# Split first load of the final combine stage, and a one-slot shift of the second layernorm chain in the attention schedule

A Trainium2 kernel in raw Bass, reviewed for correctness before it was run.

## The reference

~~~python
import numpy as np
import jax
import jax.numpy as jnp
def _softmax(x, axis=-1):
    return jax.nn.softmax(x, axis=axis)
def _gelu(x):
    return jax.nn.gelu(x, approximate=True)
def _silu(x):
    return jax.nn.silu(x)
def _sigmoid(x):
    return jax.nn.sigmoid(x)
def _layernorm(x, axis=-1, eps=1e-05):
    m = jnp.mean(x, axis=axis, keepdims=True)
    v = jnp.var(x, axis=axis, keepdims=True)
    return (x - m) / jnp.sqrt(v + eps)
def _scatter_add(tgt, idx, src, axis=0):
    return tgt.at[idx].add(src)
def _segment_sum(src, seg, n):
    return jax.ops.segment_sum(src, seg, n)
kernel_name = 'mk_sandwich_d1_jaxref_r4_72d827'
def setup_inputs(seed: int=0):
    np.random.seed(seed)
    _w = jnp.asarray
    def _L0_attn_setup():
        import jax, jax.numpy as jnp
        import numpy as np
        D_MODEL = 256
        NUM_HEADS = 16
        D_H = D_MODEL // NUM_HEADS
        BATCH, SEQ = (4, 512)
        key = jax.random.key(seed)
        kx, kq, kk, kv, ko = jax.random.split(key, 5)
        sigma = (2.0 / (D_MODEL + D_MODEL)) ** 0.5
        def trunc(k):
            return jax.random.truncated_normal(k, -3.0, 3.0, (D_MODEL, D_MODEL), dtype=jnp.float32) * sigma
        return {'x': jax.random.normal(kx, (BATCH, SEQ, D_MODEL), dtype=jnp.float32), 'Wq': trunc(kq), 'Wk': trunc(kk), 'Wv': trunc(kv), 'Wo': trunc(ko)}
    _L0_attn_in = _L0_attn_setup()
    def _L0_ffn_setup():
        import jax, jax.numpy as jnp
        import numpy as np
        ALPHA = 1.702
        LIMIT = 7.0
        TOP_K = 2
        key = jax.random.key(seed)
        ks = jax.random.split(key, 4)
        B, S, H, E, I = (2, 256, 256, 8, 512)
        return {'hidden_states': jax.random.normal(ks[0], (B, S, H), jnp.float32), 'router_weight': jax.random.normal(ks[1], (E, H), jnp.float32), 'router_bias': jnp.zeros((E,), jnp.float32), 'gate_up_proj': jax.random.normal(ks[2], (E, H, 2 * I), jnp.float32) * 0.02, 'gate_up_bias': jnp.zeros((E, 2 * I), jnp.float32), 'down_proj': jax.random.normal(ks[3], (E, I, H), jnp.float32) * 0.02, 'down_bias': jnp.zeros((E, H), jnp.float32)}
    _L0_ffn_in = _L0_ffn_setup()
    _d = {'L0_attn_x': _L0_attn_in['x'], 'L0_attn_Wq': _L0_attn_in['Wq'], 'L0_attn_Wk': _L0_attn_in['Wk'], 'L0_attn_Wv': _L0_attn_in['Wv'], 'L0_attn_Wo': _L0_attn_in['Wo'], 'L0_ffn_router_weight': _L0_ffn_in['router_weight'], 'L0_ffn_router_bias': _L0_ffn_in['router_bias'], 'L0_ffn_gate_up_proj': _L0_ffn_in['gate_up_proj'], 'L0_ffn_gate_up_bias': _L0_ffn_in['gate_up_bias'], 'L0_ffn_down_proj': _L0_ffn_in['down_proj'], 'L0_ffn_down_bias': _L0_ffn_in['down_bias']}
    _x0 = _d['L0_attn_x']
    _d['L0_attn_x'] = jax.random.normal(jax.random.fold_in(jax.random.key(seed), 1), (8, 1024, 256), dtype=_x0.dtype)
    del _x0
    return _d
def reference(L0_attn_x, L0_attn_Wq, L0_attn_Wk, L0_attn_Wv, L0_attn_Wo, L0_ffn_router_weight, L0_ffn_router_bias, L0_ffn_gate_up_proj, L0_ffn_gate_up_bias, L0_ffn_down_proj, L0_ffn_down_bias):
    def _L0_attn_ref(x, Wq, Wk, Wv, Wo):
        import jax, jax.numpy as jnp
        import numpy as np
        D_MODEL = 256
        NUM_HEADS = 16
        D_H = D_MODEL // NUM_HEADS
        BATCH, SEQ = (4, 512)
        B, S, D = x.shape
        H, Dh = (NUM_HEADS, D_H)
        q = jnp.einsum('oi,bsi->bso', Wq, x)
        k = jnp.einsum('oi,bsi->bso', Wk, x)
        v = jnp.einsum('oi,bsi->bso', Wv, x)
        q = q.reshape(B, S, H, Dh).transpose(0, 2, 1, 3)
        k = k.reshape(B, S, H, Dh).transpose(0, 2, 1, 3)
        v = v.reshape(B, S, H, Dh).transpose(0, 2, 1, 3)
        scale = 1.0 / jnp.sqrt(jnp.asarray(Dh, dtype=x.dtype))
        score = jnp.einsum('bhnd,bhmd->bhnm', q, k) * scale
        causal = jnp.tril(jnp.ones((S, S), dtype=bool))
        score = jnp.where(causal, score, -jnp.inf)
        attn = jax.nn.softmax(score, axis=-1)
        out = jnp.einsum('bhnm,bhmd->bhnd', attn, v)
        out = out.transpose(0, 2, 1, 3).reshape(B, S, D)
        return jnp.einsum('oi,bsi->bso', Wo, out)
    def _L0_ffn_ref(hidden_states, router_weight, router_bias, gate_up_proj, gate_up_bias, down_proj, down_bias):
        import jax, jax.numpy as jnp
        import numpy as np
        ALPHA = 1.702
        LIMIT = 7.0
        TOP_K = 2
        B, S, H = hidden_states.shape
        E, _, two_I = gate_up_proj.shape
        I = two_I // 2
        flat = hidden_states.reshape(B * S, H)
        logits = flat @ router_weight.T + router_bias
        scores = jax.nn.softmax(logits, axis=-1)
        topk_w, topk_idx = jax.lax.top_k(scores, TOP_K)
        gu = jnp.einsum('th,ehn->ten', flat, gate_up_proj) + gate_up_bias
        gate = jnp.minimum(gu[..., :I], LIMIT)
        up = jnp.clip(gu[..., I:], -LIMIT, LIMIT)
        glu = gate * jax.nn.sigmoid(gate * ALPHA)
        act = (up + 1.0) * glu
        down = jnp.einsum('tei,eih->teh', act, down_proj) + down_bias
        gathered = jnp.take_along_axis(down, topk_idx[:, :, None], axis=1)
        out = (gathered * topk_w[:, :, None]).sum(axis=1)
        return out.reshape(B, S, H)
    x = L0_attn_x
    x = x + _layernorm(_L0_attn_ref(_layernorm(x, axis=-1), L0_attn_Wq, L0_attn_Wk, L0_attn_Wv, L0_attn_Wo), axis=-1)
    x = x + _layernorm(_L0_ffn_ref(_layernorm(x, axis=-1), L0_ffn_router_weight, L0_ffn_router_bias, L0_ffn_gate_up_proj, L0_ffn_gate_up_bias, L0_ffn_down_proj, L0_ffn_down_bias), axis=-1)
    return x
_drawn_inputs = setup_inputs
def setup_inputs(seed=0):
    import zlib
    import numpy as np
    out = dict(_drawn_inputs(seed))
    spreads = {'L0_ffn_router_bias': (0.0, 0.486),
     'L0_ffn_gate_up_bias': (0.0, 0.1),
     'L0_ffn_down_bias': (0.0, 0.1)}
    factors = {}
    for name, (base, spread) in spreads.items():
        noise = np.random.default_rng([zlib.crc32(name.encode()), seed]).standard_normal(out[name].shape)
        drawn = base * np.exp(spread * noise) if base else spread * noise
        out[name] = jnp.asarray(drawn.astype(out[name].dtype))
    for name, factor in factors.items():
        out[name] = (out[name] * factor).astype(out[name].dtype)
    return out
~~~

## The kernel before

This version passed the check below.

Parts that the change does not touch are left out, as marked.

~~~python
from contextlib import ExitStack
import concourse.bass as bass
from concourse import mybir
ALU = mybir.AluOpType
ACT = mybir.ActivationFunctionType
AX = mybir.AxisListType
F32 = mybir.dt.float32
BF16 = mybir.dt.bfloat16
I32 = mybir.dt.int32
U32 = mybir.dt.uint32
P = 128
QUAD = 32
B, S, D = 8, 1024, 256
T = B * S
H, DH = 16, 16
KT = D // P
HALF = 512
NB = HALF // P
SB = S // P
PARTS = 3
E, I = 8, 512
TOPK = 2
KI = I // P
EPS = 1e-5
SCALE = DH ** -0.5
ALPHA, LIMIT = 1.702, 7.0
MASKED = -1.0e30
ROWS = 6 * DH
ROWS_M = ROWS + 2
ROW = D + 5
REGION = T + P
TILES = T * TOPK // P + E - 1
DUMMY = E * REGION
SPARE = 14
ENTRIES = TILES + 6
RX, WX = 4, 4
BESIDE = 47
ENDING = 4
class Marks:
# ... lines 40 to 44 left out
    def wait(self, engine):
        engine.wait_ge(self.sem, self.start + self.n)
def due(starts, offset, slot):
    return [n for n, start in enumerate(starts) if start + offset == slot]
def combine_stage(sem, acc, x1, x1_in, out, free, small):
    STEPS, SHARED = 2 * B, 2 * B - 3
    LOADED = [range(0, 1), range(1, 2)] + [range(n, n + 2) for n in range(2, STEPS, 2)]
    halves = [part.rearrange("p (s c d) -> p s c d", c=NB, d=D) for part in free]
    stats = small[:, 0:384].rearrange("p (s c d) -> p s c d", s=STEPS, c=NB)
    mv = small[:, 384:512].rearrange("p (s c d) -> p s c d", s=STEPS, c=NB)
    std, rstd, shift = (small[:, at:at + 64].rearrange("p (s c) -> p s c", s=STEPS) for at in (512, 576, 640))
    pad = small[:, 704:705]
    def moe_of(n, steps=1):
        at = n % (STEPS // 2)
        both = halves[n // (STEPS // 2)]
        return both[:, at] if steps == 1 else both[:, at:at + steps]
    moe_in = [sem(f"e_moe_in{k}") for k in range(len(LOADED))]
    out_done = sem("e_out")
    stats_ready, mv_ready, std_ready, rstd_ready, shift_ready, normed_ready, added, added_last = (sem("e_" + n) for n in (
        "stats_ready", "mv_ready", "std_ready", "rstd_ready", "shift_ready", "normed_ready", "added", "added_last"))
    acc_v = acc[P:].rearrange("(p s c) d -> p s c d", p=P, s=STEPS)
    out_v = out.rearrange("b t d -> (b t) d").rearrange("(p s c) d -> s p c d", p=P, s=STEPS)
    def on_sync(sp):
        for k, steps in enumerate(LOADED):
            sp.dma_start(moe_of(steps.start, len(steps)), acc_v[:, steps.start] if len(steps) == 1 else acc_v[:, steps.start:steps.stop]).then_inc(moe_in[k], 16)
        for n in range(STEPS):
            if n < SHARED:
                sp.wait_ge(added, n + 1)
            else:
                sp.wait_ge(added_last, n - SHARED + 1)
            sp.dma_start(out_v[n], moe_of(n)).then_inc(out_done, 16)
        sp.wait_ge(out_done, STEPS * 16)
    def on_gpsimd(pool):
        pool.wait_ge(x1_in, T // P * 16)
        for n in range(SHARED):
            pool.wait_ge(normed_ready, n + 1)
            pool.tensor_tensor(moe_of(n), moe_of(n), x1[:, n * NB:(n + 1) * NB], ALU.add).then_inc(added, 1)
    def on_scalar(act):
        act.preload_act_table(ACT.Sqrt)
        def root(n):
            act.wait_ge(mv_ready, n + 1)
            act.activation(std[:, n], mv[:, n, :, 1], ACT.Sqrt, bias=EPS).then_inc(std_ready, 1)
        def normalise(n):
            act.wait_ge(shift_ready, n + 1)
            for c in range(NB):
                last = act.activation(moe_of(n)[:, c], moe_of(n)[:, c], ACT.Identity, scale=rstd[:, n, c:c + 1], bias=shift[:, n, c:c + 1])
            last.then_inc(normed_ready, 1)
        root(0)
        for n in range(1, STEPS):
            root(n)
            normalise(n - 1)
        normalise(STEPS - 1)
    def on_vector(dve):
        def moments(n):
            dve.wait_ge(moe_in[[n in steps for steps in LOADED].index(True)], 16)
            for c in range(NB):
                last = dve.bn_stats(stats[:, n, c], moe_of(n)[:, c])
            last.then_inc(stats_ready, 1)
            dve.wait_ge(stats_ready, n + 1)
            dve.memset(pad, 0.0)
            for c in range(NB):
                last = dve.bn_aggr(mv[:, n, c], stats[:, n, c])
            last.then_inc(mv_ready, 1)
        def scales(n):
            dve.wait_ge(std_ready, n + 1)
            dve.reciprocal(rstd[:, n], std[:, n]).then_inc(rstd_ready, 1)
            dve.wait_ge(rstd_ready, n + 1)
            dve.scalar_tensor_tensor(shift[:, n], mv[:, n, :, 0], -1.0, rstd[:, n], ALU.mult, ALU.mult).then_inc(shift_ready, 1)
        moments(0)
        for n in range(1, STEPS):
            moments(n)
            scales(n - 1)
        scales(STEPS - 1)
        dve.wait_ge(x1_in, T // P * 16)
        for n in range(SHARED, STEPS):
            dve.wait_ge(normed_ready, n + 1)
            dve.tensor_tensor(moe_of(n), moe_of(n), x1[:, n * NB:(n + 1) * NB], ALU.add).then_inc(added_last, 1)
    return on_sync, on_gpsimd, on_scalar, on_vector
def attention_layer(nc, x, wq_t, wk_t, wv_t, wo_t, router_t, router_bias, qk_parts, v_aug, o_t, rden, x1, xs, acc, consts, ident_b, after,
                    constants_in, kept, expert_weights, w_dn_in, biases_in, gate_up, arena, x1_all, x1_in, load_x1, out):
    HEADS, QUADS = B * H, B * H // 4
    SETS, AHEAD = 3, 6
    MAXC = [(i, k0, min(HALF, (i + 1) * P - k0)) for i in range(SB) for k0 in range(0, (i + 1) * P, HALF)]
    EXPC = [(j, q0 := max(j * P, bank * HALF), (bank + 1) * HALF - q0)
            for bank in range(2) for j in range(SB) if j * P < (bank + 1) * HALF]
    NM, NE = len(MAXC), len(EXPC)
    FIRST = sum(q0 < HALF for j, q0, w in EXPC)
    RS, RE, RP, RJ = 3, 3, 16, 4
    ROWS_AT, HIGH_AT = 7, 3
    LOWEST = -3.0e38
    DIAGONAL = [c for c, (j, q0, w) in enumerate(EXPC) if q0 == j * P]
    ND = len(DIAGONAL)
    PAIRS, PER = T // 256, 4
    WIDE = 2 * P
    HEAD_SLOTS = NM // 4
    BEGIN = -AHEAD * HEAD_SLOTS
    EARLY = 4
    A_AT = [BEGIN - 22 + 3 * a for a in range(EARLY)] + [BEGIN - 9, BEGIN - 2] + [NE * (a - 6) - 4 for a in range(6, PAIRS)]
    V_AT = [BEGIN - 8 + a for a in range(EARLY)] + [start + 6 for start in A_AT[EARLY:]]
    FIRST_EVEN = 6
    LATE = PAIRS - PER
    C_AT = [NE * (r + 4) + 3 for r in range(LATE)] + [NE * QUADS + d for d in (3, 8, 26, 30)]
    GROUPS = [range(PER * b, PER * b + PER) for b in range(B - 2)] + [range(r, r + 2) for r in range(LATE - PER, PAIRS, 2)]
    G_AT = [C_AT[pairs[-1]] for pairs in GROUPS]
    SCATTERS = [(n, k) for n, pairs in enumerate(GROUPS) for k in range(len(pairs) * 2 * TOPK)]
    STEADY = range(B - 2)
    EVEN = [30 + d for turn in range(0, 4 * NE, NE) for d in (turn, turn + 6, turn + 7, turn + 9, turn + 10)]
    S_AT = [G_AT[n] + (30 + k if n == B - 3 else EVEN[k] if n in STEADY else 27 + (n > B - 2) + k) for n, k in SCATTERS]
    LATE_TABLE_AT = G_AT[-1] + 28
    TABLE_AT, CLEAR_AT = G_AT[B - 3] + 29, max(S_AT) + 4
    TILE_AT = [NE * QUADS + 1 + 2 * n for n in range(BESIDE)]
    SLOTS = range(A_AT[0] - 6, TILE_AT[-1] + 2)
    MOMENTS = [(r, k) for slot, k, r in sorted((C_AT[r] + 3 + 6 * k, k, r) for r in range(PAIRS) for k in range(2))]
    def groups_due(steady, late, slot, slack=0):
        return [n for n, start in enumerate(G_AT) if start + (steady if n in STEADY else late + slack * (n > B - 2)) == slot]
    def rows_due(steady, quick, late, slot):
        return [r for r, start in enumerate(C_AT) if start + (steady if r < LATE else quick if r < LATE + 2 else late) == slot]
    def pairs_due(early, steady, slot):
        return [n for n, start in enumerate(A_AT) if start + (early if n < FIRST_EVEN else steady) == slot]
    LOADS = 12
    NEVER = SLOTS.stop + NE * QUADS
    Q_STORES = 4
    const32, const16, c32, c16, consts_in = constants_in
    base, table, minus_e = kept
    iota_e = consts["iota_e"]
    with ExitStack() as ctx:
        def sb(name, shape, dt=F32):
            return ctx.enter_context(nc.sbuf_tensor(name, shape, dt))
        def sem(name):
            return ctx.enter_context(nc.semaphore(name))
        space, w_dn, b_dn, b_gu, gate_up_bias, down, down_bias = expert_weights
        w_qk = space[:, 0:1024].rearrange("p (k n) -> p k n", k=KT)
        w_v = space[:, 1024:1536].rearrange("p (k n) -> p k n", k=KT)
# ... lines 178 to 247 left out
        REST = ENTRIES - BESIDE
# ... lines 249 to 268 left out
        ps_s = ctx.enter_context(nc.psum_tensor("ps_s", [P, RS, HALF], F32))
        ps_e = ctx.enter_context(nc.psum_tensor("ps_e", [P, RE, HALF], F32))
        ps_o = ctx.enter_context(nc.psum_tensor("ps_o", [P, HALF], F32))
        ps_w = ctx.enter_context(nc.psum_tensor("ps_w", [P, HALF], F32))
# ... lines 273 to 315 left out
        x1_v = x1.rearrange("(n c p) d -> n p c d", c=2, p=P)
        acc_v = acc[P:].rearrange("(p g n) d -> p g (n d)", p=P, g=16)
        o_v = o_t.rearrange("(b t q) (s z d) (j c) -> b j t z q s d c", b=B, t=KT, s=4, z=2, c=WIDE)[:, :, :, 0]
        den_v = o_t.rearrange("(b q) (s r) (j c n) -> b j r q s c n", b=B, s=4, j=PER, n=H * WIDE // P)[:, :, DH]
# ... lines 320 to 358 left out
        def _(sp):
# ... lines 360 to 380 left out
            def load_weights(n, u, later=False):
                e = sp.value_load(table[0:1, 1, bass.ds(n, 1)], min_val=0, max_val=E - 1)
                sp.dma_start(w_gu[u + 2 if later and u >= 2 else u].unsqueeze(1), gate_up[bass.ds(e, 1)].rearrange("e (k p) n -> p e k n", p=P)).then_inc(w_in[u], 16)
            sp.dma_start(c32[:], const32).then_inc(consts_in, 16)
            sp.dma_start(c16_in, const16).then_inc(consts_in, 16)
            for a in range(EARLY):
                sp.dma_start(x_of(a), x_v[a]).then_inc(ax_in[a] if a < 2 else ax_early, 16)
            for j, w in enumerate((wq_t, wk_t)):
                sp.dma_start(w_qk[:, :, j * D:(j + 1) * D], w.rearrange("(k p) n -> p k n", p=P)).then_inc(qkv_w_in, 16)
            sp.dma_start(w_v, wv_t.rearrange("(k p) n -> p k n", p=P)).then_inc(qkv_w_in, 16)
# ... lines 391 to 397 left out
            for g in SLOTS:
                quad, c = divmod(g, NE)
                for n in due(TILE_AT, 0, g):
# ... lines 401 to 407 left out
                    load_weights(n + WX, n % WX, later=(n + WX >= BESIDE))
                for a in due([max(start + (7 if a < FIRST_EVEN else 9), BEGIN + 1 if a >= EARLY else SLOTS.start) for a, start in enumerate(A_AT)], 0, g):
                    u, b, j = a % 2, a // PER, a % PER
                    sp.wait_ge(a_p3, 2 * a + 2)
# ... lines 412 to 414 left out
                    if a >= EARLY:
                        store_values(a)
                for a in due([SLOTS.start - 1 if a == 5 else start - (1 if a < FIRST_EVEN else 9) for a, start in enumerate(A_AT)], 0, g):
                    if EARLY <= a + 2 < PAIRS:
                        sp.wait_ge(a_xn, a - 1 if a < EARLY else a + 1)
                        sp.dma_start(ax[:, a % 2], x_v[a + 2]).then_inc(ax_in[a % 2], 16)
                if g == BEGIN:
# ... lines 422 to 432 left out
                    for early in range(SETS):
                        load_values(early)
                for r in rows_due(-6, -6, -14, g):
                    u, b, j = r % 2, r // PER, r % PER
                    sp.wait_ge(c_den, r + 1)
                    sp.dma_start(rden[r].rearrange("h (c t) -> (h c) t", c=P // H), den[:, u]).then_inc(rd_out[u], 16)
                for r in rows_due(-5, -4, -12, g):
                    u = r % 2
                    sp.wait_ge(rd_out[u], (r // 2 + 1) * 16)
# ... lines 442 to 449 left out
                    sp.dma_start(cx[:, u], x_v[r]).then_inc(cx_in[u], 16)
                if 0 < quad and quad + 2 < QUADS and c == 0:
                    for u in range(2):
                        sp.wait_ge(qk_out[u], ((quad + 2) // 4 + 1) * PER // 2 * Q_STORES * 16)
                    sp.wait_ge(e_done, quad * NE * 4)
                    load_heads(quad + 2)
                if 0 <= quad < QUADS and c == 6:
                    sp.wait_ge(o_copied, 2 * quad + 1)
                    sp.dma_start(o_t[quad, :, 0:HALF], ot[:, 0]).then_inc(o_out[0], 16)
                if 0 < quad <= QUADS and c == 2:
                    sp.wait_ge(o_copied, 2 * quad)
                    sp.dma_start(o_t[quad - 1, :, HALF:S], ot[:, 1]).then_inc(o_out[1], 16)
                    if quad + 2 < QUADS:
                        for u in range(2):
                            sp.wait_ge(v_out[u], ((quad + 2) // 4 + 1) * PER // 2 * 16)
                        load_values(quad + 2)
                if 2 <= quad < 10 and c == 10:
                    sp.dma_start(acc_v[:, (quad - 2) * 2:(quad - 1) * 2],
                                 blank[:, 0:1024].unsqueeze(1).broadcast_to([P, 2, 1024])).then_inc(acc_zero, 16)
                for r in rows_due(-8, -8, -17, g):
                    u, b, j = r % 2, r // PER, r % PER
                    sp.wait_ge(o_out[j // 2], (4 * b + 4) * 16)
# ... lines 472 to 483 left out
                if g == NE * (QUADS - 1) + 4:
# ... lines 485 to 491 left out
                    for s in range(RX):
                        load(s, s)
                for r in due(C_AT, 9, g):
                    sp.wait_ge(c_x1, r + 1)
                    sp.dma_start(x1_v[r], x1_sb[:, r % 2]).then_inc(x1_out[r % 2], 16)
                if g == NE * 27:
                    for u in range(2):
                        sp.wait_ge(qk_out[u], PAIRS // 2 * Q_STORES * 16)
                        sp.wait_ge(v_out[u], PAIRS // 2 * 16)
                    sp.wait_ge(a_v, PAIRS)
                    sp.dma_start(b_gu.rearrange("p e m -> p (e m)"), gate_up_bias).then_inc(biases_in, 16)
                    sp.dma_start(b_dn.rearrange("p e d -> p (e d)"),
# ... lines 504 to 521 left out
            for u in range(2):
                sp.wait_ge(x1_out[u], PAIRS // 2 * 16)
                sp.wait_ge(o_out[u], QUADS * 16)
            sp.wait_ge(acc_zero, 10 * 16)
# ... lines 526 to 530 left out
        def _(pool):
# ... lines 532 to 560 left out
            for g in SLOTS:
                for u, (at, done_by, n) in enumerate(((BEGIN - 2, a_p3, 2 * EARLY + 2), (BEGIN + 6, a_p3, 2 * EARLY + 4), (BEGIN + 9, s_mlo, 2))):
                    if g == at:
                        pool.wait_ge(done_by, n)
                        pool.memset(ks[ROWS:ROWS_M, u * 4:u * 4 + 4], -1.0).then_inc(ones, 1)
                        pool.wait_ge(ones, u + 1)
                if 0 <= g < NE * QUADS and g % NE in DIAGONAL:
                    quad, c = divmod(g, NE)
                    at = c * 4 % RP
# ... lines 570 to 573 left out
                head, part = divmod(g - BEGIN, HEAD_SLOTS)
                if part == 1 and 1 <= head <= HEADS:
                    n = head - 1
                    pool.wait_ge(s_mhi, n + 1)
                    pool.tensor_tensor(mpart[:, 1], rmax[:, n % 2], mpart[:, 0], ALU.subtract).then_inc(s_mlo, 1)
                if part == 2 and 1 <= head <= HEADS:
                    n = head - 1
                    slot = n % (SETS * 4)
                    pool.wait_ge(rows_sb, n + 1)
                    pool.dma_start(qs[ROWS:ROWS_M, slot], mrow[:]).then_inc(rows_in, 16)
                for a in pairs_due(-4, -14, g):
                    u = a % 2
                    pool.wait_ge(a_agg, a + 1)
                    if a >= 2:
                        pool.wait_ge(a_xn, a - 1)
                    pool.tensor_tensor(a_var[:, u], a_mv[:, u, :, 1], consts["eps"][:, 0:2], ALU.add).then_inc(a_varred, 1)
                    pool.tensor_tensor(a_minus[:, u], a_mv[:, u, :, 0], consts["minus"][:, 0:2], ALU.mult).then_inc(a_negated, 1)
                    pool.wait_ge(a_varred, a + 1)
                    pool.tensor_tensor(a_rstd[:, u], a_var[:, u], consts["power"][:, 0:2], ALU.pow).then_inc(a_rooted, 1)
                    pool.wait_ge(a_negated, a + 1)
                    pool.wait_ge(a_rooted, a + 1)
                    pool.tensor_tensor(a_shift[:, u], a_minus[:, u], a_rstd[:, u], ALU.mult).then_inc(a_shifted, 1)
                for r in due(C_AT[0:LATE], -3, g):
                    u = r % 2
                    pool.wait_ge(o_loads[u], (r // 2 + 1) * KT * 16)
                    pool.wait_ge(rd_loads[u], (r // 2 + 1) * KT * 16)
                    pool.tensor_tensor(o_in[:, u], o_in[:, u], rd_in[:, u], ALU.mult).then_inc(c_on, 1)
                for k, offsets in enumerate(((5, 4, 4), (10, 10, 10))):
                    for r in rows_due(*offsets, g):
                        u, n = r % 2, MOMENTS.index((r, k))
                        pool.wait_ge(c_agg, n + 1)
                        if r >= 2:
                            pool.wait_ge(c_yn if k == 0 else c_hn, r - 1)
                        pool.tensor_tensor(c_var[:, k, u], c_mv[:, k, u, :, 1], consts["eps"][:, 0:2], ALU.add).then_inc(c_varred, 1)
                        pool.tensor_tensor(c_minus[:, k, u], c_mv[:, k, u, :, 0], consts["minus"][:, 0:2], ALU.mult).then_inc(c_negated, 1)
                        pool.wait_ge(c_varred, n + 1)
                        pool.tensor_tensor(c_rstd[:, k, u], c_var[:, k, u], consts["power"][:, 0:2], ALU.pow).then_inc(c_rooted, 1)
                        pool.wait_ge(c_negated, n + 1)
                        pool.wait_ge(c_rooted, n + 1)
                        pool.tensor_tensor(c_shift[:, k, u], c_minus[:, k, u], c_rstd[:, k, u], ALU.mult).then_inc(c_shifted, 1)
                for r in due(C_AT[0:LATE], 7, g):
                    u = r % 2
                    pool.wait_ge(c_yn, r + 1)
                    pool.wait_ge(cx_in[u], (r // 2 + 1) * 16)
                    if r >= 2:
                        pool.wait_ge(x1_out[u], r // 2 * 16)
                        pool.wait_ge(c_hn, r - 1)
                    pool.tensor_tensor(x1_sb[:, u], y[:, u], cx[:, u], ALU.add).then_inc(c_x1, 1)
# ... lines 622 to 652 left out
        def _(dve):
# ... lines 654 to 866 left out
            for g in SLOTS:
                for a in due((BEGIN - 18, BEGIN - 16, BEGIN - 14, BEGIN - 12), 0, g):
                    dve.memset(vout_of(a + 2), 1.0).then_inc(v_ones, 1)
                for s in range(4):
                    m = (g - BEGIN) * 4 + s
                    if 0 <= m < HEADS * NM + NM and m % NM == ROWS_AT and m >= NM:
                        max_rows(m // NM - 1)
                    if 0 <= m < HEADS * NM:
                        maximum(m)
                    if s == 0:
                        for r in rows_due(-6, -6, -15, g):
                            u = r % 2
                            dve.wait_ge(den_in[u], (r // 2 + 1) * 16)
                            dve.reciprocal(den[:, u], den[:, u]).then_inc(c_den, 1)
                        for r in rows_due(NEVER, -2, -4, g):
                            u = r % 2
                            dve.wait_ge(o_loads[u], (r // 2 + 1) * KT * 16)
                            dve.wait_ge(rd_loads[u], (r // 2 + 1) * KT * 16)
                            dve.wait_ge(c_on, r)
                            dve.tensor_tensor(o_in[:, u], o_in[:, u], rd_in[:, u], ALU.mult).then_inc(c_on, 1)
                        for r in rows_due(NEVER, 7, 7, g):
                            u = r % 2
                            dve.wait_ge(c_yn, r + 1)
# ... lines 890 to 895 left out
                            choose(n, 0)
                    if s == 1:
                        for n in groups_due(22, 21, g):
                            choose(n, 1)
                        for n in groups_due(27, NEVER, g):
                            place(n, 0)
                        for a in pairs_due(-6, -16, g):
                            x_there(dve, a)
                            if a >= 1:
                                dve.wait_ge(a_agg, a)
                            for t in range(2):
                                last = dve.bn_stats(a_stats[:, t], x_of(a)[:, t])
                            last.then_inc(a_st, 1)
                        for r in due(C_AT, 3, g):
                            dve.wait_ge(c_raw, r + 1)
                            if r >= 1:
                                dve.wait_ge(c_agg, MOMENTS.index((r - 1, 0)) + 1)
                            for t in range(2):
                                last = dve.bn_stats(c_stats[:, 0, t], y[:, r % 2, t])
                            last.then_inc(c_st, 1)
                        for r in due(C_AT, 9, g):
                            dve.wait_ge(c_x1, r + 1)
                            if r >= 1:
                                dve.wait_ge(c_agg, MOMENTS.index((r - 1, 1)) + 1)
                            for t in range(2):
                                last = dve.bn_stats(c_stats[:, 1, t], x1_sb[:, r % 2, t])
                            last.then_inc(c_st, 1)
                        for r in rows_due(17, 18, 18, g):
                            half, t = r // PER % 2, r % PER * 2
                            dve.wait_ge(c_lg, r + 1)
                            for c in range(t, t + 2):
                                last = dve.max(top[:, half, c], logits[:, half, c])
                            last.then_inc(c_top, 1)
                        for r in rows_due(18, 19, 19, g):
                            half, t = r // PER % 2, r % PER * 2
                            dve.wait_ge(c_top, r + 1)
                            for c in range(t, t + 2):
                                last = dve.max_index(top_at[:, half, c], top[:, half, c], logits[:, half, c])
                            last.then_inc(c_ix, 1)
                    if s == 2:
                        for n in groups_due(25, 22, g):
                            choose(n, 2)
                        for n in groups_due(27, 24, g, 1):
                            place(n, 1)
                        for n in groups_due(28, 25, g, 1):
                            place(n, 2)
                        for n in groups_due(29, 26, g, 1):
                            place(n, 3)
                    if s == 3:
                        for n in groups_due(NEVER, 23, g, 1):
                            place(n, 0)
                        for a in due(A_AT, 2, g):
                            remainder(a, 0)
                        for a in due(A_AT, 4, g):
                            remainder(a, 1)
                        for a in pairs_due(-5, -15, g):
                            u = a % 2
                            dve.wait_ge(a_st, a + 1)
                            if a >= 2:
                                dve.wait_ge(a_shifted, a - 1)
                            for t in range(2):
                                last = dve.bn_aggr(a_mv[:, u, t], a_stats[:, t])
                            last.then_inc(a_agg, 1)
                        for k, offsets in enumerate(((4, 3, 3), (9, 9, 9))):
                            for r in rows_due(*offsets, g):
                                u, n = r % 2, MOMENTS.index((r, k))
                                dve.wait_ge(c_st, n + 1)
                                if r >= 2:
                                    dve.wait_ge(c_shifted, MOMENTS.index((r - 2, k)) + 1)
                                for t in range(2):
                                    last = dve.bn_aggr(c_mv[:, k, u, t], c_stats[:, k, t])
                                last.then_inc(c_agg, 1)
                        for r in rows_due(16, 17, 17, g):
                            half, t = r // PER % 2, r % PER * 2
                            dve.wait_ge(c_r, r + 1)
                            dve.tensor_tensor(logits[:, half, t:t + 2], ps_w[:, 0:2 * E].rearrange("p (c e) -> p c e", e=E),
                                              bias_r[:].unsqueeze(1).broadcast_to([P, 2, E]), ALU.add).then_inc(c_lg, 1)
                early_table(g - TABLE_AT)
                late_table(g - LATE_TABLE_AT)
                if g == NE * (QUADS - 1) + 9:
                    dve.wait_ge(biases_in, 2 * 16)
                    dve.tensor_scalar(b_gu[:, :, KI:2 * KI], b_gu[:, :, KI:2 * KI], 1.0, None, ALU.add).then_inc(one_more, 1)
                if g == NE * QUADS:
                    dve.wait_ge(one_more, 1)
# ... lines 980 to 1009 left out
        def _(act):
            act.preload_act_table(ACT.Exp)
            act.wait_ge(v_ones, 1)
            def exponential(g, s):
                quad, c = divmod(g, NE)
                j, q0, w = EXPC[c]
                n = g * 4 + s
                if s == 0 and g >= RP // 4:
                    act.wait_ge(pv_done, g - RP // 4 + 1)
                act.wait_ge(e_scores, n + 1)
# ... lines 1020 to 1030 left out
            def first_part(a, m):
                u, n = a % 2, 2 * a + m
                bank = ps_s[:, m] if a < EARLY else ps_w[:]
                act.wait_ge(a_qk, n + 1)
                if m == 0 and a >= EARLY:
                    act.wait_ge(qk_out[u], a // 2 * Q_STORES * 16)
                act.activation(parts_of(a)[:, 0, 2 * m:2 * m + 2], bank.rearrange("p (w t) -> p w t", w=2), ACT.Copy).then_inc(a_p1, 1)
# ... lines 1038 to 1062 left out
            for g in SLOTS:
# ... lines 1064 to 1067 left out
                for s in range(4):
                    if 0 <= g + 1 < NE * QUADS:
                        exponential(g + 1, s)
                    head, m = divmod((g - BEGIN) * 4 + s, NM)
                    if m == HIGH_AT and 1 <= head <= HEADS:
                        high(head - 1)
                    if s == 1:
                        if 0 <= quad < QUADS and c == FIRST + 1:
                            head_out(quad, 0)
                        if 0 < quad <= QUADS and c == 1:
                            head_out(quad - 1, 1)
                    if s == 2:
# ... lines 1080 to 1105 left out
                        for a in pairs_due(-2, -10, g):
                            u = a % 2
                            act.wait_ge(a_shifted, a + 1)
                            if a >= 1:
                                act.wait_ge(a_tps, a)
                            for t in range(2):
                                last = act.activation(xn[:, t], x_of(a)[:, t], ACT.Identity, bias=a_shift[:, u, t:t + 1],
                                                      scale=a_rstd[:, u, t:t + 1])
                            last.then_inc(a_xn, 1)
                        for r in due(C_AT, 1, g):
                            act.wait_ge(c_w, r + 1)
                            if r >= 2:
                                act.wait_ge(c_x1, r - 1)
                            act.activation(y[:, r % 2], w_view(ps_w[:]), ACT.Copy).then_inc(c_raw, 1)
                        for r in due(C_AT, 6, g):
                            u = r % 2
                            act.wait_ge(c_shifted, MOMENTS.index((r, 0)) + 1)
                            for t in range(2):
                                last = act.activation(y[:, u, t], y[:, u, t], ACT.Identity, bias=c_shift[:, 0, u, t:t + 1],
                                                      scale=c_rstd[:, 0, u, t:t + 1])
                            last.then_inc(c_yn, 1)
                        for r in rows_due(11, 12, 12, g):
                            u, b = r % 2, r // PER
                            act.wait_ge(c_shifted, MOMENTS.index((r, 1)) + 1)
                            if r % PER == 0 and b >= 2:
                                act.wait_ge(scattered[b % 2], scatters_before(b) * 16)
                            for t in range(2):
                                last = act.activation(h[:, b % 2, r % PER * 2 + t, 0:D], x1_sb[:, u, t], ACT.Identity,
                                                      bias=c_shift[:, 1, u, t:t + 1], scale=c_rstd[:, 1, u, t:t + 1])
                            last.then_inc(c_hn, 1)
                        for r in due(C_AT, 14, g):
                            act.wait_ge(c_tps, r + 1)
                            if r >= 1:
                                act.wait_ge(c_r, r)
                            act.activation(h_t[:], ps_w[:].rearrange("p (k t) -> p k t", k=KT), ACT.Copy).then_inc(c_ht, 1)
                        for n in groups_due(20, 21, g):
                            tiles = len(GROUPS[n]) * 2
                            act.wait_ge(g_ex_in, n + 1)
                            if n >= 1:
                                act.wait_ge(g_row, n)
                            act.activation(ex[:, 0:tiles], diff[:, 0:tiles], ACT.Exp).then_inc(g_ex, 1)
                if g == NE * (QUADS - 1) + 10:
# ... lines 1148 to 1171 left out
            for u in range(2):
                act.wait_ge(x1_out[u], PAIRS // 2 * 16)
            act.wait_ge(gu_ps, 2 * BESIDE)
            for fours in (range(0, T // P // RX), range(T // P // RX, (TILES - ENDING - BESIDE) // RX)):
# ... lines 1176 to 1196 left out
        def _(pe):
# ... lines 1198 to 1202 left out
            def max_scores(m):
                head, c = divmod(m, NM)
                i, k0, w = MAXC[c]
                slot = head % (SETS * 4)
                if c == 0 and head % 4 == 0:
                    pe.wait_ge(loads[head // 4 % SETS], (head // (SETS * 4) + 1) * LOADS * 16)
                if m >= RS:
                    pe.wait_ge(s_cmax, m - RS + 1)
                if c == ROWS_AT + 1 and head >= 1:
                    pe.wait_ge(rows_sb, head)
                pe.matmul(ps_s[:, m % RS, 0:w], qs[0:ROWS, slot, i * P:(i + 1) * P], ks[0:ROWS, slot, k0:k0 + w],
                          start=True, stop=True).then_inc(s_scores, 1)
            def max_rows(n):
# ... lines 1216 to 1218 left out
            def exp_scores(g, s):
                quad, c = divmod(g, NE)
                slot = quad % SETS * 4 + s
                j, q0, w = EXPC[c]
                n = g * 4 + s
                if c == 0:
                    pe.wait_ge(rows_in, (quad * 4 + s + 1) * 16)
                if n >= RE:
                    pe.wait_ge(e_done, n - RE + 1)
                pe.matmul(ps_e[:, n % RE, 0:w], ks[0:ROWS_M, slot, j * P:(j + 1) * P], qs[0:ROWS_M, slot, q0:q0 + w],
                          start=True, stop=True).then_inc(e_scores, 1)
            def weigh(g):
# ... lines 1231 to 1233 left out
                if c == 0:
                    pe.wait_ge(v_loads[u], (quad // SETS + 1) * 16)
                if c in (0, FIRST) and g > 0:
                    pe.wait_ge(o_copied, 2 * quad + (c == FIRST))
                if c in DIAGONAL:
# ... lines 1239 to 1288 left out
            def project(r, t):
                u = r % 2
                if t == 0:
                    bank_free()
                    used.append((c_raw, r + 1))
                if r == 0 and t == 0:
                    pe.wait_ge(c_weights_in, 48)
                if t == 0:
# ... lines 1297 to 1333 left out
            def gate_or_up(n, i, w, u, half, first=False, later=False):
                mine = w_gu[w + 2 if later and w >= 2 else w]
                if not first:
                    pe.wait_ge(up_ready, n - 1)
# ... lines 1338 to 1357 left out
            for g in SLOTS:
# ... lines 1359 to 1363 left out
                for s in range(4):
                    m = (g - BEGIN) * 4 + s
                    if 0 <= m < HEADS * NM:
                        max_scores(m)
                    if NM <= m < HEADS * NM + NM and m % NM == ROWS_AT:
                        max_rows(m // NM - 1)
                    if 0 <= g + 1 < NE * QUADS:
# ... lines 1371 to 1376 left out
                    if s == 1:
# ... lines 1378 to 1387 left out
                        for a in due(V_AT, -1, g):
                            values(a, 0)
                        for r in due(C_AT, 0, g):
                            project(r, 0)
                        for r in due(C_AT, 1, g):
                            project(r, 1)
                        for r in due(C_AT, 14, g):
                            turn_rows(r)
                        for r in rows_due(16, 17, 17, g):
                            route(r, 1)
                        for n in groups_due(NEVER, 23, g, 1):
                            rank(n)
                    if s == 2:
                        for a in due(A_AT, 3, g):
                            q_or_k(a, 1, (0,))
                        for r in rows_due(15, 16, 16, g):
                            route(r, 0)
                if g == NE * (QUADS - 1) + 9:
# ... lines 1406 to 1445 left out
def ffn_attention_kernel(nc, x, wq_t, wk_t, wv_t, wo_t, router_t, router_bias, gate_up, gate_up_bias, down, down_bias,
                         const32, const16, out):
    def scratch(name, shape, dt=F32):
        return nc.dram_tensor(name, shape, dt, kind="Internal").ap()
# ... lines 1450 to 1456 left out
    with ExitStack() as ctx:
        def sb(name, shape, dt=F32):
            return ctx.enter_context(nc.sbuf_tensor(name, shape, dt))
# ... lines 1460 to 1469 left out
        consts_in, weights_in, biases_in, x1_in = (ctx.enter_context(nc.semaphore(n)) for n in (
            "consts_in", "expert_weights_in", "expert_biases_in", "x1_in"))
        consts, at = {}, 0
        for name, width in COLUMNS:
            consts[name] = c32[:, at:at + width]
            at += width
        for n, name in enumerate(("ident_b", "ones_b", "before_b")):
            consts[name] = c16[:, n * P:(n + 1) * P]
        x1_sb = arena[:, 8192:24576].rearrange("p (n d) -> p n d", d=D)
# ... lines 1479 to 1484 left out
COLUMNS = (("ident", P), ("iota_e", E), ("row", 1), ("region", E), ("tile_at", ENTRIES), ("tile", ENTRIES), ("landed", ENTRIES),
# ... lines 1486 to 1502 left out
def kernel(L0_attn_x, L0_attn_Wq, L0_attn_Wk, L0_attn_Wv, L0_attn_Wo, L0_ffn_router_weight, L0_ffn_router_bias,
# ... lines 1504 to 1520 left out
    for name, a in arrays.items():
        given["in_" + name] = np.ascontiguousarray(a)
        args.append(nc.dram_tensor("in_" + name, given["in_" + name].shape, mybir.dt.from_np(given["in_" + name].dtype),
                                   kind="ExternalInput").ap())
    args.append(nc.dram_tensor("out_x", (B, S, D), F32, kind="ExternalOutput").ap())
# ... lines 1526 to 1528 left out
~~~

## The change

The final combine stage should start sooner. Its first load of four column blocks becomes two DMAs of two blocks each, so that VectorE can begin `bn_stats` on blocks 0 and 1 while blocks 2 and 3 are still arriving. In the attention schedule, the second layernorm's moments, scale computation and normalisation move one slot later for all row pairs before `LATE`, which gives the residual add on GpSimd more time. `MOMENTS` is changed to match, so the shared counters keep the order in which the work is issued.

~~~diff
--- before.py
+++ after.py
@@ -65,8 +65,12 @@
     acc_v = acc[P:].rearrange("(p s c) d -> p s c d", p=P, s=STEPS)
     out_v = out.rearrange("b t d -> (b t) d").rearrange("(p s c) d -> s p c d", p=P, s=STEPS)
     def on_sync(sp):
         for k, steps in enumerate(LOADED):
+            if k == 0:
+                for c in (0, 2):
+                    sp.dma_start(moe_of(0)[:, c:c + 2], acc_v[:, 0, c:c + 2]).then_inc(moe_in[0], 16)
+                continue
             sp.dma_start(moe_of(steps.start, len(steps)), acc_v[:, steps.start] if len(steps) == 1 else acc_v[:, steps.start:steps.stop]).then_inc(moe_in[k], 16)
         for n in range(STEPS):
             if n < SHARED:
                 sp.wait_ge(added, n + 1)
@@ -97,8 +101,10 @@
     def on_vector(dve):
         def moments(n):
             dve.wait_ge(moe_in[[n in steps for steps in LOADED].index(True)], 16)
             for c in range(NB):
+                if n == 0 and c == 2:
+                    dve.wait_ge(moe_in[0], 32)
                 last = dve.bn_stats(stats[:, n, c], moe_of(n)[:, c])
             last.then_inc(stats_ready, 1)
             dve.wait_ge(stats_ready, n + 1)
             dve.memset(pad, 0.0)
@@ -153,9 +159,9 @@
     LATE_TABLE_AT = G_AT[-1] + 28
     TABLE_AT, CLEAR_AT = G_AT[B - 3] + 29, max(S_AT) + 4
     TILE_AT = [NE * QUADS + 1 + 2 * n for n in range(BESIDE)]
     SLOTS = range(A_AT[0] - 6, TILE_AT[-1] + 2)
-    MOMENTS = [(r, k) for slot, k, r in sorted((C_AT[r] + 3 + 6 * k, k, r) for r in range(PAIRS) for k in range(2))]
+    MOMENTS = [(r, k) for slot, k, r in sorted((C_AT[r] + 3 + (7 if r < LATE else 6) * k, k, r) for r in range(PAIRS) for k in range(2))]
     def groups_due(steady, late, slot, slack=0):
         return [n for n, start in enumerate(G_AT) if start + (steady if n in STEADY else late + slack * (n > B - 2)) == slot]
     def rows_due(steady, quick, late, slot):
         return [r for r, start in enumerate(C_AT) if start + (steady if r < LATE else quick if r < LATE + 2 else late) == slot]
@@ -597,9 +603,9 @@
                     u = r % 2
                     pool.wait_ge(o_loads[u], (r // 2 + 1) * KT * 16)
                     pool.wait_ge(rd_loads[u], (r // 2 + 1) * KT * 16)
                     pool.tensor_tensor(o_in[:, u], o_in[:, u], rd_in[:, u], ALU.mult).then_inc(c_on, 1)
-                for k, offsets in enumerate(((5, 4, 4), (10, 10, 10))):
+                for k, offsets in enumerate(((5, 4, 4), (11, 10, 10))):
                     for r in rows_due(*offsets, g):
                         u, n = r % 2, MOMENTS.index((r, k))
                         pool.wait_ge(c_agg, n + 1)
                         if r >= 2:
@@ -912,9 +918,9 @@
                                 dve.wait_ge(c_agg, MOMENTS.index((r - 1, 0)) + 1)
                             for t in range(2):
                                 last = dve.bn_stats(c_stats[:, 0, t], y[:, r % 2, t])
                             last.then_inc(c_st, 1)
-                        for r in due(C_AT, 9, g):
+                        for r in rows_due(10, 9, 9, g):
                             dve.wait_ge(c_x1, r + 1)
                             if r >= 1:
                                 dve.wait_ge(c_agg, MOMENTS.index((r - 1, 1)) + 1)
                             for t in range(2):
@@ -955,9 +961,9 @@
                                 dve.wait_ge(a_shifted, a - 1)
                             for t in range(2):
                                 last = dve.bn_aggr(a_mv[:, u, t], a_stats[:, t])
                             last.then_inc(a_agg, 1)
-                        for k, offsets in enumerate(((4, 3, 3), (9, 9, 9))):
+                        for k, offsets in enumerate(((4, 3, 3), (10, 9, 9))):
                             for r in rows_due(*offsets, g):
                                 u, n = r % 2, MOMENTS.index((r, k))
                                 dve.wait_ge(c_st, n + 1)
                                 if r >= 2:
@@ -1123,9 +1129,9 @@
                             for t in range(2):
                                 last = act.activation(y[:, u, t], y[:, u, t], ACT.Identity, bias=c_shift[:, 0, u, t:t + 1],
                                                       scale=c_rstd[:, 0, u, t:t + 1])
                             last.then_inc(c_yn, 1)
-                        for r in rows_due(11, 12, 12, g):
+                        for r in rows_due(12, 12, 12, g):
                             u, b = r % 2, r // PER
                             act.wait_ge(c_shifted, MOMENTS.index((r, 1)) + 1)
                             if r % PER == 0 and b >= 2:
                                 act.wait_ge(scattered[b % 2], scatters_before(b) * 16)
~~~

## The check

The check is the build for the chip, then a run in the instruction-level simulator with its race detector on. The run must end, and the outputs must be finite and agree with the reference within bounds. The ways it can end:

A. it passes
B. a data race: two accesses to the same memory (SBUF, PSUM or DRAM) that nothing orders, a PSUM bank conflict among them
C. a semaphore race: a wait that different increments can meet, or an increment or clear that is not ordered with a wait and can change what the wait sees
D. deadlock or hang: instructions wait on each other for ever, whether the build finds the cycle, the simulator stops, or the run times out
E. NaN or inf turns up in an output or on the way
F. wrong values: finite, but they differ from the reference by more than the check allows
G. a read of memory that was never written or still holds another tile's data, or an access out of bounds
H. the build refuses the kernel: no space, an operand or instruction that the hardware rules do not allow, or a check of the builder such as low-precision accumulation
I. the chip stops the program with an error

## The review, before the run

**First load of the combine stage (least trusted).** SP now issues two DMAs back to back:

`sp.dma_start(moe_of(0)[:, c:c + 2], acc_v[:, 0, c:c + 2]).then_inc(moe_in[0], 16)` for c = 0 and c = 2.

Nothing waits between them, so both are in flight on one semaphore, which runs from 0 to 32. VectorE enters `moments(0)` with `dve.wait_ge(moe_in[...], 16)`, reads blocks 0 and 1, and only at `c == 2` waits for 32.

The wait for 32 is sound, because it needs both full increments. The wait for 16 is not. Either DMA's sixteen can meet it, or a mix such as 9 from the first and 7 from the second. Blocks 0 and 1 belong to the first DMA only, and 16 does not name that DMA.

Issue from the same queue does not repair this. The Trainium skill's "DMA: Bandwidth & Descriptors" says each participating SDMA engine posts its own +1 and that completion is not FIFO per issuing engine. It describes this very case of two in-flight DMAs on one semaphore and prescribes one semaphore per in-flight transfer.

The rest of the visible code keeps to that rule or waits at full totals:
- Every other combine load has its own `moe_in[k]`, nine in all before the change.
- `x1_out`, `qk_out`, `o_out` and `rd_out` are split by buffer slot.
- `biases_in` (2*16), `c_weights_in` (48) and `out_done` are waited on at their full totals.
- `o_out[1]` is issued only after `o_copied`, and `rows_in` only after `rows_sb`. Reuse of the single buffers `ot[:, 1]` and `mrow` presumably serialises those increments, though the waits that do so are in lines left out.

The new wait for 16 is the only one seen with two unordered increments that can meet it. A race detector should report the semaphore. The underlying hazard is `bn_stats` reading blocks 0 and 1 while they are being written. Values may still come out right in a simulated order where the first DMA finishes first.

**Rest of the combine stage: safe.** Both sides of each half have shape [P, 2, 256]. ScalarE's in-place normalise of step 0 follows `shift_ready`, which follows VectorE's wait for 32. Steps 1 to 15 keep their own semaphores.

**Order of `MOMENTS`: safe.** NE = 12, QUADS = 32, PAIRS = 32, LATE = 28.
- For r < 28, C = 12(r+4)+3. First-moment stats are at C+3 and second at C+10; the next pair's first is at C+15.
- At the boundary, r = 27 has C = 375 and its second moments at 385. Then r = 28 has its first at 390, r = 29 its first at 395, r = 28 its second at 396 and r = 29 its second at 401.
- DVE stats, DVE aggregation and the GpSimd scales (386, 391, 396, 397, 402) follow the same order, so the `c_st`, `c_agg` and `c_shifted` indices still match. Late rows keep 9, 9, 10, 12.

**Deadlock in the shifted chain: none found.** The chain is:
- GpSimd residual add at C+7;
- DVE stats at C+10 s=1 and aggregation at C+10 s=3;
- GpSimd scales at C+11;
- ScalarE `h` at C+12;
- PE `turn_rows` at C+14.

It moves forward in slots throughout. At C+10 the DVE also runs `max_rows` at s=3. That appears to need GpSimd's `s_mlo` from the same slot, which comes before the GpSimd work at C+11. No cycle appears.

**Buffer reuse in the shifted chain: safe.** `c_stats` waits on the previous aggregation. `c_mv` waits on `c_shifted` of r-2. `c_rstd` and `c_shift` wait on `c_hn`. `x1_sb` waits on both `x1_out` and `c_hn`. The ScalarE write to `h` keeps its `scattered` wait and runs one slot later than before. The PSUM bank `ps_w` is not used by the moved steps.

**Numerics and build.** No arithmetic, dtype or allocation changes, and no new operand form appears.

The main doubt is whether the detector treats two DMAs of one SP queue as completing in order, in which case this would pass.

Chances: A 21%, B 7%, C 67%, D 2%, E 0.5%, F 1%, G 0.5%, H 0.5%, I 0.5%.

Forecast: C.

## The result

The version failed with a semaphore race.

~~~text
SemaphoreRace: DVE (I-19283) waits for semaphore $237 e_moe_in0 >= 16, which can be met by SP (I-3449) (incremented it to 16) and also by SP (I-3450) (incremented it to 32): on hardware the wait may pass after either.
~~~

## The repair

A later version passed the same check. Against the failing version:

~~~diff
--- before.py
+++ after.py
@@ -53,28 +53,28 @@
     stats = small[:, 0:384].rearrange("p (s c d) -> p s c d", s=STEPS, c=NB)
     mv = small[:, 384:512].rearrange("p (s c d) -> p s c d", s=STEPS, c=NB)
     std, rstd, shift = (small[:, at:at + 64].rearrange("p (s c) -> p s c", s=STEPS) for at in (512, 576, 640))
     pad = small[:, 704:705]
     def moe_of(n, steps=1):
         at = n % (STEPS // 2)
         both = halves[n // (STEPS // 2)]
         return both[:, at] if steps == 1 else both[:, at:at + steps]
     moe_in = [sem(f"e_moe_in{k}") for k in range(len(LOADED))]
-    out_done = sem("e_out")
+    out_done, moe_rest = sem("e_out"), sem("e_moe_rest")
     stats_ready, mv_ready, std_ready, rstd_ready, shift_ready, normed_ready, added, added_last = (sem("e_" + n) for n in (
         "stats_ready", "mv_ready", "std_ready", "rstd_ready", "shift_ready", "normed_ready", "added", "added_last"))
     acc_v = acc[P:].rearrange("(p s c) d -> p s c d", p=P, s=STEPS)
     out_v = out.rearrange("b t d -> (b t) d").rearrange("(p s c) d -> s p c d", p=P, s=STEPS)
     def on_sync(sp):
         for k, steps in enumerate(LOADED):
             if k == 0:
                 for c in (0, 2):
-                    sp.dma_start(moe_of(0)[:, c:c + 2], acc_v[:, 0, c:c + 2]).then_inc(moe_in[0], 16)
+                    sp.dma_start(moe_of(0)[:, c:c + 2], acc_v[:, 0, c:c + 2]).then_inc(moe_in[0] if c == 0 else moe_rest, 16)
                 continue
             sp.dma_start(moe_of(steps.start, len(steps)), acc_v[:, steps.start] if len(steps) == 1 else acc_v[:, steps.start:steps.stop]).then_inc(moe_in[k], 16)
         for n in range(STEPS):
             if n < SHARED:
                 sp.wait_ge(added, n + 1)
             else:
                 sp.wait_ge(added_last, n - SHARED + 1)
             sp.dma_start(out_v[n], moe_of(n)).then_inc(out_done, 16)
         sp.wait_ge(out_done, STEPS * 16)
@@ -97,19 +97,19 @@
         for n in range(1, STEPS):
             root(n)
             normalise(n - 1)
         normalise(STEPS - 1)
     def on_vector(dve):
         def moments(n):
             dve.wait_ge(moe_in[[n in steps for steps in LOADED].index(True)], 16)
             for c in range(NB):
                 if n == 0 and c == 2:
-                    dve.wait_ge(moe_in[0], 32)
+                    dve.wait_ge(moe_rest, 16)
                 last = dve.bn_stats(stats[:, n, c], moe_of(n)[:, c])
             last.then_inc(stats_ready, 1)
             dve.wait_ge(stats_ready, n + 1)
             dve.memset(pad, 0.0)
             for c in range(NB):
                 last = dve.bn_aggr(mv[:, n, c], stats[:, n, c])
             last.then_inc(mv_ready, 1)
         def scales(n):
             dve.wait_ge(std_ready, n + 1)
~~~

## Which parts matter

Each of these was run through the same check:

- only the part of the repair at lines 62 to 62 (from `out_done = sem("e_out")`) of the failing version: failed with a semaphore race, as before
- the repair without its part at lines 71 to 71 (from `sp.dma_start(moe_of(0)[:, c:c + 2], acc_v[:, 0, c:c + 2]).then_inc(moe`) of the failing version: failed with a semaphore race, as before
- the repair without its part at lines 106 to 106 (from `dve.wait_ge(moe_in[0], 32)`) of the failing version: deadlocked ("DeadlockException: Deadlock detected! / simulate(): machine quiescent with 41 timeline(s) still parked — deadlock: /   core 0 I-19286: parked on SemWait { wait: SyncWait { sync_type: semaphore, id: 237, ant_name: Some("e_moe_in0"), wait_mode: sem_ge_imm, wait_value: Some(32), wait_reg: None }, receive_overhead_ns: 7 }")

## Why

**The fault.** Two lines of the combine stage cause it together. On SP, the loop `for c in (0, 2):` issues two DMAs, and both end in `.then_inc(moe_in[0], 16)`. On VectorE, `moments(0)` starts with `dve.wait_ge(moe_in[[n in steps for steps in LOADED].index(True)], 16)`. For n = 0 that is a wait for 16 on `moe_in[0]`.

**The arithmetic.** Before the change one DMA carried all four column blocks and raised `moe_in[0]` from 0 to 16, so a wait for 16 meant that this DMA had landed. After the change the semaphore ends at 32, made of two increments of 16. SP waits for nothing between the two DMAs, and VectorE gives no signal between them, so either can finish first.

The value 16 therefore no longer names the DMA that brings blocks 0 and 1. This is the tool's text: the wait `>= 16` "can be met by SP (I-3449) (incremented it to 16) and also by SP (I-3450) (incremented it to 32)". In the shown code only the two split DMAs increment `e_moe_in0`, so those are the two SP instructions named.

The second wait, `dve.wait_ge(moe_in[0], 32)`, is not the one named. It needs both increments in full, in whatever order they come.

**The repair.** It adds the semaphore `moe_rest`, sends the second DMA's increment there, and changes the wait at `c == 2` to `dve.wait_ge(moe_rest, 16)`. Now `moe_in[0]` gets 16 from the first DMA only, and `moe_rest` gets 16 from the second only. Each wait names one transfer and the blocks read after it. This cures the ordering, and the early start on blocks 0 and 1 is kept.

**What the runs of parts show.**
- The declaration at line 62 alone changes no increment and no wait. The race stays.
- Without the change at line 71, both DMAs still raise `moe_in[0]`, so the first wait is as ambiguous as before and the race is reported. In that variant nothing shown would increment `moe_rest`; the run ended with the race, and no hang on that wait is reported.
- Without the change at line 106, the race is gone, but the count no longer adds up. In code order SP issues the DMA for blocks 0 and 1, which takes `moe_in[0]` to 16, and then the DMA for blocks 2 and 3, which raises `moe_rest`. It never raises `moe_in[0]` again. On VectorE, after the wait for 16 and two `bn_stats`, `dve.wait_ge(moe_in[0], 32)` asks for 32. The report shows an instruction parked on `e_moe_in0` with `wait_value: Some(32)`. There is no cycle behind that wait: no increment remains that could meet it.

Lines 71 and 106 are thus needed together, and line 62 declares the semaphore they share. Leaving out line 62 alone was not run.

**What has nothing to do with it.** The one-slot shift of the second layernorm chain (`MOMENTS`, the offsets 10, 10, 11 and 12) is untouched by the repair and is in the passing version.

**What is not settled.** No run shows whether a data race or wrong values would have followed had the semaphore check not stopped the run. Keeping one semaphore and waiting for 32 before block 0 should also remove the ambiguity, at the price of the early start (not run).

## On a chip

It can do harm on a chip. The Trainium skill's "DMA: Bandwidth & Descriptors" says that each engine of a DMA posts its own +1 and that two DMAs in flight on one semaphore were observed on trn2 to let a wait pass with partitions still stale. By the code, `bn_stats` could then take wrong statistics for blocks 0 and 1 of step 0, although the later normalise would read landed data; no run above shows this on hardware.

## The review in hindsight

The review was right, and the deciding step was "16 does not name that DMA". It set the total of 32 against a wait for 16, noted that no wait stands between the two DMAs, and separated the sound wait for 32 from the unsound one. The tool names the same semaphore, the same value and two SP instructions.

Comparing the new wait with the others shown also held up. Waits at full totals, such as `biases_in` at 2*16, were cleared, and the other combine loads have a semaphore each.

The review kept a doubt that the detector might take two DMAs of one SP queue as completing in order. The message "on hardware the wait may pass after either" settles that for this wait: the checker does not take the increments of these two DMAs on `moe_in[0]` as landing in order. The shifted layernorm chain, which the review worked through slot by slot and cleared, is in the passing version unchanged.

## What to carry to other kernels

When one DMA is split so that a consumer can start on the first piece, give each piece its own semaphore. A wait for part of a total shared by transfers in flight does not say which of them landed, even when one engine issues them in order. A wait for the full total does not have this ambiguity. When an increment moves to another semaphore, move every wait that counted on it in the same edit, or the old count may no longer be reachable.
